# A change to a kernel

A Trainium2 kernel in raw Bass. Each change is traced through the code before it is run; then its result is given, and at the end why.

## The inputs

From the reference program:

~~~python
kernel_name = 'mk_conv_seq_d4_conv_nchw512_r4_b485a4'
~~~

The reference program's inputs, by name, type and shape:

~~~text
x: float32 [2, 128, 16, 16]
L0_conv_gamma: float32 [128]
L0_conv_beta: float32 [128]
L0_conv_wq: float32 [128, 128]
L0_conv_bq: float32 [128]
L0_conv_wk: float32 [128, 128]
L0_conv_bk: float32 [128]
L0_conv_wv: float32 [128, 128]
L0_conv_bv: float32 [128]
L0_conv_wp: float32 [128, 128]
L0_conv_bp: float32 [128]
L1_conv_Wq: float32 [16, 128]
L1_conv_bq: float32 [16]
L1_conv_Wk: float32 [16, 128]
L1_conv_bk: float32 [16]
L1_conv_Wv: float32 [128, 128]
L1_conv_bv: float32 [128]
L1_conv_gamma_pam: float32 [1]
L1_conv_gamma_cam: float32 [1]
L2_conv_Wq: float32 [192, 128]
L2_conv_Wk: float32 [192, 128]
L2_conv_Wv: float32 [128, 128]
L2_conv_Wout: float32 [128, 128]
L2_conv_bout: float32 [128]
L3_conv_norm_g: float32 [128, 1, 1]
L3_conv_q_w: float32 [128, 128]
L3_conv_q_dw: float32 [128, 1, 3, 3]
L3_conv_k_w: float32 [128, 128]
L3_conv_k_dw: float32 [128, 1, 3, 3]
L3_conv_v_w: float32 [128, 128]
L3_conv_v_dw: float32 [128, 1, 3, 3]
L3_conv_out_w: float32 [128, 128]
L3_conv_out_norm_g: float32 [128, 1, 1]
L3_conv_ff_g1: float32 [128, 1, 1]
L3_conv_ff_w1: float32 [256, 128]
L3_conv_ff_g2: float32 [256, 1, 1]
L3_conv_ff_w2: float32 [128, 256]
~~~

## The kernel

This version passes the check below. Parts that the changes do not touch are left out, as marked.

~~~python
import concourse.bass as bass
from concourse import mybir
from contextlib import ExitStack
NB = 2
C = 128
H = W = 16
N = H * W
NT = N // 128
CQ = C // 8
HEADS, D = 8, 16
QUAD = 32
HG = C // QUAD
NG = HEADS // HG
EMB = 64
HID = 2 * C
TAPS = 9
PARTS = 3
PAIRS = C // D
GN_GROUP = 4
EPS_GN, EPS_LN = 1e-6, 1e-5
PACK_A = [("gmean", C),
          ("gamma", 1), ("beta", 1), ("bq0", 1), ("bk0", 1), ("bv0", 1), ("bp0", 1),
# ... lines 23 to 25 left out
FIRST_A = PACK_A[:-5]
PACK_B = [("wqT1", C), ("wkT1", C), ("wvT1", C),
          ("wqx", C), ("wkx", C), ("wqe", C), ("wke", C), ("emb", N), ("headcol", HEADS),
          ("wvx", NG * C), ("wout", C)]
PACK_C = [("w1x1T", 3 * C), ("cmean", C), ("headmask", C), ("outwT", C), ("w1T", HID), ("w2T", HID), ("kdw", TAPS), ("vdw", TAPS)]
def places(pack):
    at, out = 0, {}
    for name, width in pack:
        out[name] = (at, at + width)
        at += width
    return out, at
def build(nc, x, pack_a, pack_b, pack_c, taps, out):
    fp32 = mybir.dt.float32
    ALU = mybir.AluOpType
    ACT = mybir.ActivationFunctionType
    AX = mybir.AxisListType
    with ExitStack() as ctx:
        def sb(name, shape):
            return ctx.enter_context(nc.sbuf_tensor(name, shape, fp32))
        def sb16(name, shape):
            return ctx.enter_context(nc.sbuf_tensor(name, shape, mybir.dt.bfloat16))
        def sem(name):
            return ctx.enter_context(nc.semaphore(name))
        at_a, width_a = places(PACK_A)
        at_b, width_b = places(PACK_B)
        at_c, width_c = places(PACK_C)
        wa, wb, wc = sb("wa", [128, width_a]), sb("wb", [128, width_b]), sb("wc", [128, width_c])
        def A(name):
            return wa[:, at_a[name][0]:at_a[name][1]]
        def B(name):
            return wb[:, at_b[name][0]:at_b[name][1]]
        def K(name):
            return wc[:, at_c[name][0]:at_c[name][1]]
        ident = A("ident")
        tapw = sb("tapw", [128, TAPS * 2 * C])
        convw = sb("convw", [128, TAPS, 2, C])
        wg = sb("wg", [128, 3 * C])
        wpvT = sb("wpvT", [128, C])
        bias0 = sb("bias0", [128, 1])
        gbv = sb("gbv", [128, 1])
        outwc = sb("outwc", [128, C])
        outws = sb("outws", [128, 2])
        w1c = sb("w1c", [128, HID])
        w1g = sb("w1g", [128, HID])
        w2c = sb("w2c", [128, 2, C])
# ... lines 71 to 74 left out
        def per_batch(name, shape):
            return [sb(f"{name}_{b}", shape) for b in range(NB)]
# ... lines 77 to 103 left out
        stacks_dram = [nc.dram_tensor(f"stacks_{n}", (HEADS, D, PAIRS, N), mybir.dt.bfloat16, kind="Internal").ap() for n in "qk"]
# ... lines 105 to 109 left out
        LAG = 3
        p2 = [sb(f"p2_{i}", [128, NT, N]) for i in range(P2_RING)]
        pT2 = [sb(f"pT2_{i}", [128, NT, N]) for i in range(PT2_RING)]
        rb2, o2 = per_batch("rb2", [128, N]), per_batch("o2", [128, N])
        x3, xc3 = per_batch("x3", [128, N]), per_batch("xc3", [128, N])
        st3 = per_batch("st3", [128, 4, NT, 6])
        mv3 = per_batch("mv3", [128, 4, NT, 2])
        ve3 = per_batch("ve3", [128, 4, NT])
        rs3 = per_batch("rs3", [128, 4, NT])
        fsh = [per_batch(f"fsh{dx}", [128, H + 2, W]) for dx in range(3)]
        vacc = sb("vacc", [128, H, W])
        vprod = [p2[n // NT][:, n % NT, :].rearrange("p (h w) -> p h w", h=H) for n in range(TAPS - 1)]
        kacc = per_batch("kacc", [128, 2, H, W])
        kc = per_batch("kc", [128, N])
        nmk, sumk, rsk = per_batch("nmk", [128, 1]), per_batch("sumk", [128, 1]), per_batch("rsk", [128, 2])
        ek, ekT = per_batch("ek", [128, N]), per_batch("ekT", [128, NT, C])
        v3 = per_batch("v3", [128, NT, C])
        mq, sq, rq = (per_batch(n, [128, NT, HEADS]) for n in ("mq", "sq", "rq"))
        qs, eq, qn = (per_batch(n, [128, NT, HEADS, D]) for n in ("qs", "eq", "qn"))
        qT, cm = per_batch("qT", [128, N]), per_batch("cm", [128, C])
# ... lines 130 to 133 left out
        bank = [ctx.enter_context(nc.psum_tensor(f"bank{i}", [128, 512], fp32)) for i in range(8)]
        def tiles(t, n=NT):
            return t[:, :].rearrange("p (t c) -> p t c", t=n)
        LA, LB, LC, LD = (bank[6], bank[4]), (bank[3], bank[7]), (bank[2], bank[0]), (bank[5], bank[1])
        STEPS = NB * HEADS
        def head_of(u):
            b, n = divmod(u, HEADS)
            g, i = divmod(n, HG)
            return b, NG * i + g
        CENTRE_FIRST = [(0, 0), (0, -1)] + [(dy, dx) for dy in (-1, 0, 1) for dx in (-1, 0, 1) if (dy, dx) not in ((0, 0), (0, -1))]
        def tap(name, dy, dx):
            return K(name)[:, 3 * (dy + 1) + dx + 1:3 * (dy + 1) + dx + 2]
        def overlap(dy, dx):
            return ((slice(max(0, -dy), H - max(0, dy)), slice(max(0, -dx), W - max(0, dx))),
                    (slice(max(0, dy), H + min(0, dy)), slice(max(0, dx), W + min(0, dx))))
        NAMES = """a2_in warm_set vec a_in x_in b_in c_in tap_in zeroed mhalf_set wg_done conv_w wpv_p wpv_w bias0_w gbv_w outw_c w1g_w w1c_w
            w2g_w w2m_p w2c_w gin0_d g0_p ve0_d rstd0_d hn0_d q0_p k0_p v0_p q0_d k0_d v0_d s0_p max0_d e0_d
            rs0_d t0_p pT0_d rb0_p rb0_d pv0_p x1_d q1_p k1_p v1_p q1_d k1_d v1_d s1_p max1_d e1_d rsg1_d t1_p
            pT1_d rb1_p rb1_d pv1_p pam_d pamT_p pamT_d cen_p min_d ce_d ceT_p ceT_d co_p x2_d q2_p k2_p v2_p
            q2_d k2_d v2_d s2_p e2_d t2_p pT2e_d pT2o_d pv2_p rs2_d qh2_d rsx2_d f0_d f2_d rb2_p rb2_d o2_d w2_p
            x3_d x3T_p ve3_d rs3_d mean3_p xc3_d rb3_p f_d k3m_d ek_d ekT_p ekT_d v3_d qs_d eq_d qn_d qT_p qT_d
            ctx_p cm_d o3_p th_d s3_d yc_p yT_p ycg_d ve4_d rs4_d rb4_p x4_d x4T_p ve5_d rs5_d h_p h_d ve6_d
# ... lines 156 to 159 left out
        def _(sp):
            sp.dma_start(x0[0][:, :], x[0].rearrange("c h w -> c (h w)")).then_inc(s["x_in"], 16)
            first = at_a[FIRST_A[-1][0]][1]
            sp.dma_start(wa[:, 0:first], pack_a[:, 0:first]).then_inc(s["a_in"], 16)
            sp.dma_start(wa[:, first:width_a], pack_a[:, first:width_a]).then_inc(s["a2_in"], 16)
            sp.dma_start(wb[:, :], pack_b).then_inc(s["b_in"], 16)
            sp.dma_start(wc[:, :], pack_c).then_inc(s["c_in"], 16)
            for n in range(2):
                sp.wait_ge(s["parts_d"], n + 1)
                rows = stacks_dram[n].rearrange("h d j n -> (h d) j n")
                for j in range(0, PAIRS, PARTS):
                    width = min(PARTS, PAIRS - j)
                    src = parts2[n][:, 0:width, :] if n else parts2[n][:, j // PARTS:j // PARTS + 1, :].broadcast_to([128, width, N])
                    sp.dma_start(rows[:, j:j + width, :], src).then_inc(s["spilled"], 16)
            sp.wait_ge(s["spilled"], 16 * 2 * -(-PAIRS // PARTS))
            for g in range(NG):
                for n in range(2):
                    sp.dma_start(stack2[n][:, g::NG, :], stacks_dram[n][g::NG].rearrange("h d j n -> (d j) h n")).then_inc(s[f"stacks{g}_in"], 16)
            for b in range(NB):
                sp.wait_ge(s["y_d"], b + 1)
                sp.dma_start(out[b].rearrange("c h w -> c (h w)"), y[b][:, :]).then_inc(s["stored"], 16)
            sp.wait_ge(s["stored"], 16 * NB)
        @block.gpsimd
        def _(pool):
            nc.gpsimd.memset(mhalf[:, :], -0.5).then_inc(s["mhalf_set"], 1)
            for b in range(NB):
                for dx in range(3):
                    nc.gpsimd.memset(fsh[dx][b][:, :, :], 0.0).then_inc(s["zeroed"], 1)
            pool.wait_ge(s["mhalf_set"], 1)
            def inverse_root(dst, src, ready, done, b, width):
                pool.wait_ge(ready, b + 1)
                nc.gpsimd.tensor_tensor(dst, src, mhalf[:, 0:width], ALU.pow).then_inc(done, 1)
            for b in range(NB):
                inverse_root(sm0[b][:, 2:3], sm0[b][:, 1:2], s["ve0_d"], s["rstd0_d"], b, 1)
            pool.wait_ge(s["wg_done"], 1)
            pool.wait_ge(s["tap_in"], 16)
            for t in range(TAPS):
                nc.gpsimd.tensor_tensor(convw[:, t, :, :].rearrange("p a o -> p (a o)"), wg[:, C:3 * C],
                                        tapw[:, t * 2 * C:(t + 1) * 2 * C], ALU.mult).then_inc(s["conv_w"], 1)
            for u in range(HEADS):
                b, h = head_of(u)
                pool.wait_ge(s["q2_d"], 1)
                nc.gpsimd.tensor_scalar(qh2[:, h, :], q2[b][:, :], B("headcol")[:, h:h + 1], 1.0,
                                        ALU.mult, ALU.mult).then_inc(s["qh2_d"], 1)
            for b in range(NB):
                nc.gpsimd.memset(kacc[b][:, 1, :, :], 0.0).then_inc(s["zeroed"], 1)
            def root(n, ready, done):
                return lambda b: inverse_root(rs3[b][:, n, :], ve3[b][:, n, :], ready, done, b, NT)
            root3, root4 = root(0, s["ve3_d"], s["rs3_d"]), root(1, s["ve4_d"], s["rs4_d"])
            root5, root6 = root(2, s["ve5_d"], s["rs5_d"]), root(3, s["ve6_d"], s["rs6_d"])
            def v_sums(first, last):
                def stage(b):
                    for n in range(first, last):
                        (oy, ox), (iy, ix) = overlap(*CENTRE_FIRST[n])
                        pool.wait_ge(s["vprod_d"], n + 1)
                        if n > 1:
                            pool.wait_ge(s["vsum_d"], n - 1)
                        nc.gpsimd.tensor_add(vacc[:, oy, ox], vacc[:, oy, ox], vprod[n - 1][:, iy, ix]).then_inc(s["vsum_d"], 1)
                return stage
            for stage, b in ((root3, 0), (v_sums(1, 7), 0), (root3, 1), (v_sums(7, TAPS), 0),
                             (root4, 0), (root4, 1), (root5, 0), (root5, 1), (root6, 0), (root6, 1)):
                stage(b)
        @block.scalar
        def _(act):
            act.dma_start(x0[1][:, :], x[1].rearrange("c h w -> c (h w)")).then_inc(s["x_in"], 16)
            act.dma_start(tapw[:, :], taps.partition_broadcast(128)).then_inc(s["tap_in"], 16)
            def exps(b, src, dst, nm, sums, max_d, e_d):
                act.wait_ge(max_d, b + 1)
                for t in range(NT):
                    nc.scalar.activation(dst[b][:, t, :], tiles(src)[:, t, :], ACT.Exp, bias=nm[:, t:t + 1],
                                         accum_out=sums[:, t:t + 1]).then_inc(e_d, 1)
# ... lines 231 to 259 left out
            def head_exps(u):
                b, h = head_of(u)
                act.wait_ge(s["max2_d"], u + 1)
                if u >= P2_RING:
                    act.wait_ge(s["t2_p"], u - P2_RING + 1)
                for t in range(NT):
                    nc.scalar.activation(p2[u % P2_RING][:, t, :], tiles(bank[u % S2_BANKS])[:, t, :], ACT.Exp,
                                         bias=nmax2[b][:, h, t:t + 1], accum_out=sum2[b][:, t, h:h + 1]).then_inc(s["e2_d"], 1)
            def head_evac(u):
                act.wait_ge(s["t2_p"], u + 1)
                if u >= PT2_RING:
                    act.wait_ge(s["pv2_p"], (u - PT2_RING) // HG + 1)
                nc.scalar.activation(pT2[u % PT2_RING][:, :, :], tiles(bank[4 + u % T2_BANKS]), ACT.Copy).then_inc(s["pT2o_d"], 1)
            def rb2_evac(b):
                act.wait_ge(s["rb2_p"], b + 1)
                nc.scalar.activation(rb2[b][:, :], LA[b][:, 0:N], ACT.Copy).then_inc(s["rb2_d"], 1)
            def rs2_widen(b):
                act.wait_ge(s["rs2_d"], b + 1)
                nc.scalar.activation(rsx2[b][:, :, :, :], rsum2[b][:, :, :].unsqueeze(3).broadcast_to([128, NT, HEADS, D]),
                                     ACT.Copy).then_inc(s["rsx2_d"], 1)
            def shift_edges(b):
                act.wait_ge(s["f_d"], b + 1)
                act.wait_ge(s["zeroed"], 3 * NB)
                nc.scalar.activation(fsh[0][b][:, 1:H + 1, 1:W], fsh[1][b][:, 1:H + 1, 0:W - 1], ACT.Copy).then_inc(s["f0_d"], 1)
                nc.scalar.activation(fsh[2][b][:, 1:H + 1, 0:W - 1], fsh[1][b][:, 1:H + 1, 1:W], ACT.Copy).then_inc(s["f2_d"], 1)
            def v_products(first, last):
                def stage(b):
                    act.wait_ge(s["v1x1_p"], 1)
                    act.wait_ge(s["t2_p"], STEPS)
                    for n in range(first, last):
                        dst = vprod[n - 1] if n else vacc[:, :, :]
                        nc.scalar.activation(dst, LC[b][:, 0:N].rearrange("p (h w) -> p h w", h=H), ACT.Copy,
                                             scale=tap("vdw", *CENTRE_FIRST[n])).then_inc(s["vprod_d"], 1)
                return stage
            def q_exp(b):
                act.wait_ge(s["qs_d"], b + 1)
                nc.scalar.activation(eq[b][:, :, :, :], qs[b][:, :, :, :], ACT.Exp).then_inc(s["eq_d"], 1)
            def k_exp(b):
                act.wait_ge(s["k3m_d"], b + 1)
                nc.scalar.activation(ek[b][:, :], kc[b][:, :], ACT.Exp, bias=nmk[b][:, :],
                                     accum_out=sumk[b][:, :]).then_inc(s["ek_d"], 1)
            def ekT_evac(b):
                act.wait_ge(s["ekT_p"], b + 1)
                nc.scalar.activation(ekT[b][:, :, :], tiles(LB[b], 4)[:, 0:NT, :], ACT.Copy).then_inc(s["ekT_d"], 1)
            def v3_evac(b):
                act.wait_ge(s["v3_p"], b + 1)
                nc.scalar.activation(v3[b][:, :, :], tiles(LD[b], 4)[:, 0:NT, :], ACT.Copy).then_inc(s["v3_d"], 1)
            def qT_evac(b):
                act.wait_ge(s["qT_p"], b + 1)
                nc.scalar.activation(qT[b][:, :], LB[b][:, 0:N], ACT.Copy).then_inc(s["qT_d"], 1)
            def o3_tanh(b):
                act.wait_ge(s["o3_p"], b + 1)
                nc.scalar.activation(th[b][:, :], LA[b][:, 0:N], ACT.Tanh, scale=0.5).then_inc(s["th_d"], 1)
            def yc_evac(b):
                act.wait_ge(s["yc_p"], b + 1)
                nc.scalar.activation(ycg[b][:, :], LC[b][:, 0:N], ACT.Copy, scale=A("out_norm_g")).then_inc(s["ycg_d"], 1)
            def gelu_table(b):
                act.wait_ge(s["mhalf_set"], 1)
                nc.scalar.activation(gelu_first[:, :], mhalf[:, 0:1], ACT.Gelu).then_inc(s["table_set"], 1)
            def gelu(b):
                act.wait_ge(s["rs5_d"], b + 1)
                act.wait_ge(s["h_p"], b + 1)
                for t in range(NT):
                    nc.scalar.activation(h3[b][:, t, :], tiles(LD[b])[:, t, :], ACT.Gelu,
                                         scale=rs3[b][:, 2, t:t + 1]).then_inc(s["h_d"], 1)
            def hT_evac(b):
                act.wait_ge(s["hT_p"], b + 1)
                nc.scalar.activation(hT3[b][:, :, :], tiles(LC[b]), ACT.Copy).then_inc(s["hT_d"], 1)
            def rb6_evac(b):
                act.wait_ge(s["rb6_p"], b + 1)
                nc.scalar.activation(rb4[b][:, :], LB[b][:, 0:N], ACT.Copy).then_inc(s["rb6_d"], 1)
            def first_parts(b):
                act.wait_ge(s["q2_d"], NB)
                act.wait_ge(s["k2_d"], NB)
                for n, src in enumerate((q2[1], k2[1])):
                    nc.scalar.activation(parts2[n][:, 0, :], src[:, :], ACT.Copy).then_inc(s["part_d"], 1)
            def second_parts(b):
                for n in range(2):
                    act.wait_ge(s["rest_d"], n + 1)
                    nc.scalar.activation(parts2[n][:, 1, :], rest2[n][:, :], ACT.Copy).then_inc(s["part_d"], 1)
            first_parts(1)
            second_parts(1)
            between = {9: rs2_widen, 11: rb2_evac, 17: shift_edges}
            for u in range(STEPS + LAG):
                if u >= LAG and (u - LAG) % 2:
                    head_evac(u - LAG)
                if u < STEPS:
                    head_exps(u)
                if u in between:
                    between[u](0)
            for stage, b in ((rs2_widen, 1), (v_products(0, 4), 0), (rb2_evac, 1), (v_products(4, TAPS), 0), (k_exp, 0), (ekT_evac, 0),
                             (shift_edges, 1), (q_exp, 0), (qT_evac, 0), (v3_evac, 0),
                             (k_exp, 1), (q_exp, 1), (o3_tanh, 0), (ekT_evac, 1), (v3_evac, 1), (qT_evac, 1), (yc_evac, 0),
                             (o3_tanh, 1), (gelu_table, 1), (yc_evac, 1), (gelu, 0), (hT_evac, 0), (gelu, 1), (hT_evac, 1), (rb6_evac, 0),
                             (rb6_evac, 1)):
                stage(b)
        @block.vector
        def _(dve):
            counts = {}
            def vec_done(name):
                counts.setdefault(name, []).append(sum(len(c) for c in counts.values()) + 1)
            def vec_at(name, nth):
                return counts[name][nth - 1]
            def vec_last(name):
                return counts[name][-1]
# ... lines 365 to 375 left out
            def row_max(b, scores, ready, nm, max_d):
                dve.wait_ge(ready, b + 1)
                nc.vector.tensor_reduce(nm, tiles(scores), AX.X, ALU.max, negate=True).then_inc(max_d, 1)
# ... lines 379 to 387 left out
            for b in range(NB):
                dve.wait_ge(s["vec"], vec_at("mv0", b + 1))
                nc.vector.scalar_tensor_tensor(mv0[b][:, 1:2], mv0[b][:, 0:1], mv0[b][:, 0:1], mv0[b][:, 1:2],
                                               ALU.mult, ALU.add).then_inc(s["gin0_d"], 1)
            for b in range(NB):
                dve.wait_ge(s["g0_p"], b + 1)
# ... lines 394 to 506 left out
            dve.wait_ge(s["vec"], vec_at("outw_sum", 1))
            nc.vector.tensor_scalar(outws[:, 1:2], outws[:, 0:1], -1.0 / C, None, ALU.mult).then_inc(s["vec"], 1)
            vec_done("outw_neg")
            dve.wait_ge(s["vec"], vec_at("outw_neg", 1))
            nc.vector.tensor_scalar_add(outwc[:, :], outwc[:, :], outws[:, 1:2]).then_inc(s["outw_c"], 1)
            def centre_ff_weights(b):
                dve.wait_ge(s["w2m_p"], 1)
                nc.vector.tensor_sub(w1c[:, :], w1g[:, :], bank[3][:, 0:HID]).then_inc(s["w1c_w"], 1)
                for j in range(2):
                    nc.vector.scalar_tensor_tensor(w2c[:, j, :], bank[3][:, HID:HID + C], -0.5, w2g[:, j, :],
                                                   ALU.mult, ALU.add).then_inc(s["w2c_w"], 1)
            def head_max(u):
                b, h = head_of(u)
                dve.wait_ge(s["s2_p"], u + 1)
                nc.vector.tensor_reduce(nmax2[b][:, h, :], tiles(bank[u % S2_BANKS]), AX.X, ALU.max, negate=True).then_inc(s["max2_d"], 1)
            def head_evac(u):
                dve.wait_ge(s["t2_p"], u + 1)
                if u >= PT2_RING:
                    dve.wait_ge(s["pv2_p"], (u - PT2_RING) // HG + 1)
                nc.vector.tensor_copy(pT2[u % PT2_RING][:, :, :], tiles(bank[4 + u % T2_BANKS])).then_inc(s["pT2e_d"], 1)
            def head_sums(b):
                dve.wait_ge(s["e2_d"], NT * HEADS * (b + 1))
                nc.vector.reciprocal(rsum2[b][:, :, :], sum2[b][:, :, :]).then_inc(s["rs2_d"], 1)
            def o2_norm(b):
                dve.wait_ge(s["rb2_d"], b + 1)
                dve.wait_ge(s["pv2_p"], NG * (b + 1))
                nc.vector.tensor_mul(o2[b][:, :], bank[4 * b + 3][:, 0:N], rb2[b][:, :]).then_inc(s["o2_d"], 1)
            def x3_sum(b):
                dve.wait_ge(s["w2_p"], b + 1)
                dve.wait_ge(s["vec"], vec_at("xb2", b + 1))
                nc.vector.tensor_add(x3[b][:, :], LA[b][:, 0:N], xb2[b][:, :]).then_inc(s["x3_d"], 1)
            def x3_stats(b):
                norm_stats(b, 0, lambda t: tiles(LA[b], 4)[:, t, :], s["x3T_p"], s["ve3_d"], b + 1)
                dve.wait_ge(s["mean3_p"], b + 1)
                nc.vector.tensor_sub(xc3[b][:, :], x3[b][:, :], LB[b][:, 0:N]).then_inc(s["xc3_d"], 1)
            def f_norm(b):
                dve.wait_ge(s["rb3_p"], b + 1)
                dve.wait_ge(s["xc3_d"], b + 1)
                dve.wait_ge(s["zeroed"], 3 * (b + 1))
                nc.vector.tensor_mul(fsh[1][b][:, 1:H + 1, :], xc3[b][:, :].rearrange("p (h w) -> p h w", h=H),
                                     LA[b][:, 0:N].rearrange("p (h w) -> p h w", h=H)).then_inc(s["f_d"], 1)
            def k_taps(b, first=0, last=TAPS):
                dve.wait_ge(s["k1x1_p"], b + 1)
                k1x1 = LB[b][:, 0:N].rearrange("p (h w) -> p h w", h=H)
                for n in range(first, last):
                    dy, dx = CENTRE_FIRST[n]
                    (oy, ox), (iy, ix) = overlap(dy, dx)
                    if n == 1:
                        dve.wait_ge(s["zeroed"], 3 * NB + b + 1)
                    if n >= 2:
                        dve.wait_ge(s["vec"], vec_at("ktap", TAPS * b + n - 1))
                    if n == 0:
                        nc.vector.tensor_scalar_mul(kacc[b][:, 0, :, :], k1x1, tap("kdw", dy, dx)).then_inc(s["vec"], 1)
                    else:
                        acc = kacc[b][:, n % 2, oy, ox]
                        nc.vector.scalar_tensor_tensor(acc, k1x1[:, iy, ix], tap("kdw", dy, dx), acc, ALU.mult, ALU.add).then_inc(s["vec"], 1)
                    vec_done("ktap")
                if last < TAPS:
                    return
                dve.wait_ge(s["vec"], vec_at("ktap", TAPS * (b + 1)))
                nc.vector.tensor_add(kc[b][:, :], kacc[b][:, 0, :, :].rearrange("p h w -> p (h w)"),
                                     kacc[b][:, 1, :, :].rearrange("p h w -> p (h w)")).then_inc(s["vec"], 1)
                vec_done("kc")
                dve.wait_ge(s["vec"], vec_at("kc", b + 1))
                nc.vector.tensor_reduce(nmk[b][:, :], kc[b][:, :], AX.X, ALU.max, negate=True).then_inc(s["k3m_d"], 1)
            def k_taps_0(b):
                k_taps(b, 0, 3)
            def k_taps_3(b):
                k_taps(b, 3, 6)
            def k_taps_6(b):
                k_taps(b, 6, TAPS)
            def heads(t, b):
                return t[b][:, :, :].unsqueeze(3).broadcast_to([128, NT, HEADS, D])
            def q_max(b):
                dve.wait_ge(s["q3_p"], b + 1)
                q = tiles(LA[b], 4)[:, 0:NT, :].rearrange("p t (h d) -> p t h d", h=HEADS)
                nc.vector.tensor_reduce(mq[b][:, :, :], q, AX.X, ALU.max).then_inc(s["vec"], 1)
                vec_done("mq")
                dve.wait_ge(s["vec"], vec_at("mq", b + 1))
                nc.vector.tensor_tensor(qs[b][:, :, :, :], q, heads(mq, b), ALU.subtract).then_inc(s["qs_d"], 1)
            def q_norm(b):
                dve.wait_ge(s["eq_d"], b + 1)
                nc.vector.reduce_sum(sq[b][:, :, :], eq[b][:, :, :, :], AX.X).then_inc(s["vec"], 1)
                vec_done("sq")
                dve.wait_ge(s["vec"], vec_at("sq", b + 1))
                nc.vector.reciprocal(rq[b][:, :, :], sq[b][:, :, :]).then_inc(s["vec"], 1)
                vec_done("rq")
                dve.wait_ge(s["vec"], vec_at("rq", b + 1))
                nc.vector.tensor_tensor(qn[b][:, :, :, :], eq[b][:, :, :, :], heads(rq, b), ALU.mult).then_inc(s["qn_d"], 1)
            def k_sums(b):
                dve.wait_ge(s["ek_d"], b + 1)
                nc.vector.reciprocal(rsk[b][:, 0:1], sumk[b][:, :]).then_inc(s["vec"], 1)
                vec_done("rkr")
                dve.wait_ge(s["vec"], vec_at("rkr", b + 1))
                nc.vector.tensor_scalar(rsk[b][:, 1:2], rsk[b][:, 0:1], D ** -0.5, None, ALU.mult).then_inc(s["vec"], 1)
                vec_done("rk")
            def context(b):
                dve.wait_ge(s["ctx_p"], b + 1)
                dve.wait_ge(s["vec"], vec_at("rk", b + 1))
                nc.vector.scalar_tensor_tensor(cm[b][:, :], LC[b][:, 0:C], rsk[b][:, 1:2], K("headmask"),
                                               ALU.mult, ALU.mult).then_inc(s["cm_d"], 1)
            def silu(b):
                dve.wait_ge(s["th_d"], b + 1)
                nc.vector.scalar_tensor_tensor(s3[b][:, :], th[b][:, :], 1.0, LA[b][:, 0:N],
                                               ALU.add, ALU.mult).then_inc(s["s3_d"], 1)
            def y_stats(b):
                norm_stats(b, 1, lambda t: tiles(LD[b], 4)[:, t, :], s["yT_p"], s["ve4_d"], b + 1)
            def x4_sum(b):
                dve.wait_ge(s["rb4_p"], b + 1)
                dve.wait_ge(s["ycg_d"], b + 1)
                nc.vector.tensor_mul(x4a[b][:, :], LB[b][:, 0:N], ycg[b][:, :]).then_inc(s["vec"], 1)
                vec_done("x4a")
                dve.wait_ge(s["vec"], vec_at("x4a", b + 1))
                nc.vector.tensor_add(x4[b][:, :], x4a[b][:, :], x3[b][:, :]).then_inc(s["x4_d"], 1)
            def x4_stats(b):
                norm_stats(b, 2, lambda t: tiles(LA[b], 4)[:, t, :], s["x4T_p"], s["ve5_d"], b + 1)
            def h_stats(b):
                norm_stats(b, 3, lambda t: h3[b][:, t, :], s["h_d"], s["ve6_d"], NT * (b + 1))
            def y_sum(b):
                dve.wait_ge(s["ff_p"], b + 1)
                dve.wait_ge(s["rb6_d"], b + 1)
                nc.vector.tensor_mul(fo[b][:, :], LA[b][:, 0:N], rb4[b][:, :]).then_inc(s["vec"], 1)
                vec_done("fo")
                dve.wait_ge(s["vec"], vec_at("fo", b + 1))
                nc.vector.tensor_add(y[b][:, :], fo[b][:, :], x4[b][:, :]).then_inc(s["y_d"], 1)
            def rests(b):
                for n, src in enumerate((q2[1], k2[1])):
                    dve.wait_ge(s["part_d"], n + 1)
                    nc.vector.tensor_sub(rest2[n][:, :], src[:, :], parts2[n][:, 0, :]).then_inc(s["rest_d"], 1)
            def third_parts(b):
                for n in range(2):
                    dve.wait_ge(s["part_d"], n + 3)
                    nc.vector.tensor_sub(parts2[n][:, 2, :], rest2[n][:, :], parts2[n][:, 1, :]).then_inc(s["parts_d"], 1)
            rests(1)
            between = {0: third_parts, 2: centre_ff_weights, 8: head_sums, 12: o2_norm, 13: x3_sum, 14: x3_stats, 16: f_norm}
            for u in range(STEPS + LAG):
                if u < STEPS:
                    head_max(u)
                if u >= LAG and (u - LAG) % 2 == 0:
                    head_evac(u - LAG)
                if u in between:
                    between[u](0)
            for stage, b in ((head_sums, 1), (k_taps_0, 0), (k_taps_3, 0), (o2_norm, 1), (k_taps_6, 0), (x3_sum, 1), (x3_stats, 1),
                             (k_sums, 0), (f_norm, 1), (q_max, 0), (k_taps_0, 1), (q_norm, 0), (k_taps_3, 1), (k_taps_6, 1), (q_max, 1),
                             (context, 0), (q_norm, 1), (k_sums, 1), (silu, 0), (context, 1), (y_stats, 0), (silu, 1), (x4_sum, 0), (y_stats, 1),
                             (x4_stats, 0), (x4_sum, 1), (x4_stats, 1), (h_stats, 0), (h_stats, 1), (y_sum, 0), (y_sum, 1)):
                stage(b)
        @block.tensor
        def _(pe):
            def spread(dst, rows, width=128):
                return nc.tensor.matmul(dst, rows, ident, start=True, stop=True)
            def transposes(dst, src, done):
                for i in range(NT):
                    for t in range(NT):
                        last = nc.tensor.transpose(tiles(dst)[:, i, t * 128:(t + 1) * 128],
                                                   src[:, t, i * 128:(i + 1) * 128], ident)
                last.then_inc(done, 1)
            def keep_clock(n, dst):
                for _ in range(n):
                    nc.tensor.matmul(dst[:, :], warm[:, 0:128], warm[:, :], start=True, stop=True)
# ... lines 667 to 693 left out
            def weigh(b, p, e_d, t_p, rs, rs_d, rb_p):
                pe.wait_ge(e_d, NT * (b + 1))
                transposes(bank[4 * b], p[b], t_p)
                pe.wait_ge(rs_d, b + 1)
                for t in range(NT):
                    last = spread(bank[4 * b + 1][:, t * 128:(t + 1) * 128], rs[:, t:t + 1].broadcast_to([128, 128]))
                last.then_inc(rb_p, 1)
            def mix(b, dst, v, pT, v_d, pT_d, done):
                pe.wait_ge(v_d, b + 1)
                pe.wait_ge(pT_d, b + 1)
                for i in range(NT):
                    last = nc.tensor.matmul(dst, v[b][:, i, :], pT[b][:, i, :], start=(i == 0), stop=(i == NT - 1))
                last.then_inc(done, 1)
# ... lines 707 to 782 left out
            def head_transposes(u):
                pe.wait_ge(s["e2_d"], NT * (u + 1))
                if u >= T2_BANKS:
                    pe.wait_ge(s["pT2e_d"] if u % 2 == 0 else s["pT2o_d"], (u - T2_BANKS) // 2 + 1)
                transposes(bank[4 + u % T2_BANKS], p2[u % P2_RING], s["t2_p"])
# ... lines 788 to 800 left out
            def keep_1(b):
                keep_clock(2, LC[1][:, :])
            def keep_2(b):
                keep_clock(3, LC[b][:, :])
            def keep_3(b):
                keep_clock(3, LB[b][:, :])
            def last_mix(b):
                group_mix(NG * (b + 1) - 1)
            def column_spread(dst, rows, done):
                for t in range(NT):
                    last = spread(dst[:, t * 128:(t + 1) * 128], rows(t))
                last.then_inc(done, 1)
            def rb2_spread(b):
                pe.wait_ge(s["rsx2_d"], b + 1)
                pe.wait_ge(s["v2_d"], NB)
                column_spread(LA[b], lambda t: rsx2[b][:, t, :, :].rearrange("p h d -> p (h d)"), s["rb2_p"])
            def w2_out(b):
                pe.wait_ge(s["o2_d"], b + 1)
                nc.tensor.matmul(LA[b][:, 0:N], B("wout"), o2[b][:, :], start=True, stop=True).then_inc(s["w2_p"], 1)
            def x3_transposes(b):
                pe.wait_ge(s["x3_d"], b + 1)
                for t in range(NT):
                    last = nc.tensor.transpose(LA[b][:, t * C:(t + 1) * C], x3[b][:, t * 128:(t + 1) * 128], ident)
                last.then_inc(s["x3T_p"], 1)
                nc.tensor.matmul(LB[b][:, 0:N], K("cmean"), x3[b][:, :], start=True, stop=True).then_inc(s["mean3_p"], 1)
            def rb3_spread(b):
                pe.wait_ge(s["rs3_d"], b + 1)
                column_spread(LA[b], lambda t: rs3[b][:, 0, t:t + 1].broadcast_to([128, 128]), s["rb3_p"])
            def k_1x1(b):
                pe.wait_ge(s["f_d"], b + 1)
                nc.tensor.matmul(LB[b][:, 0:N], wg[:, 0:C], fsh[1][b][:, 1:H + 1, :].rearrange("p h w -> p (h w)"),
                                 start=True, stop=True).then_inc(s["k1x1_p"], 1)
            def conv(dst, b, j, which, done):
                pe.wait_ge(s["conv_w"], TAPS)
                for n, (dx, dy) in enumerate((dx, dy) for dx in (1, 0, 2) for dy in range(3)):
                    if dx == 0 and dy == 0:
                        pe.wait_ge(s["f0_d"], b + 1)
                    if dx == 2 and dy == 0:
                        pe.wait_ge(s["f2_d"], b + 1)
                    row = dy + j * (H // NT)
                    last = nc.tensor.matmul(dst[:, j * C:(j + 1) * C], fsh[dx][b][:, row:row + H // NT, :].rearrange("p h w -> p (h w)"),
                                            convw[:, 3 * dy + dx, which, :], start=(n == 0), stop=(n == TAPS - 1))
                if j == NT - 1:
                    last.then_inc(done, 1)
            def conv_q0(b):
                conv(LA[b], b, 0, 0, s["q3_p"])
            def conv_q1(b):
                conv(LA[b], b, 1, 0, s["q3_p"])
            def v_1x1(b):
                nc.tensor.matmul(LC[b][:, 0:N], wg[:, 2 * C:3 * C], fsh[1][b][:, 1:H + 1, :].rearrange("p h w -> p (h w)"),
                                 start=True, stop=True).then_inc(s["v1x1_p"], 1)
            def v_transposes(b):
                pe.wait_ge(s["vsum_d"], TAPS - 1)
                pe.wait_ge(s["pT2o_d"], STEPS // 2)
                for t in range(NT):
                    last = nc.tensor.transpose(LD[b][:, t * C:(t + 1) * C],
                                               vacc[:, t * (H // NT):(t + 1) * (H // NT), :].rearrange("p h w -> p (h w)"), ident)
                last.then_inc(s["v3_p"], 1)
            def conv_v0(b):
                conv(LD[b], b, 0, 1, s["v3_p"])
            def conv_v1(b):
                conv(LD[b], b, 1, 1, s["v3_p"])
            def ek_transposes(b):
                pe.wait_ge(s["ek_d"], b + 1)
                for t in range(NT):
                    last = nc.tensor.transpose(LB[b][:, t * C:(t + 1) * C], ek[b][:, t * 128:(t + 1) * 128], ident)
                last.then_inc(s["ekT_p"], 1)
            def ctx_product(b):
                pe.wait_ge(s["ekT_d"], b + 1)
                pe.wait_ge(s["v3_d"], b + 1)
                for t in range(NT):
                    last = nc.tensor.matmul(LC[b][:, 0:C], ekT[b][:, t, :], v3[b][:, t, :], start=(t == 0), stop=(t == NT - 1))
                last.then_inc(s["ctx_p"], 1)
            def q_transposes(b):
                pe.wait_ge(s["qn_d"], b + 1)
                pe.wait_ge(s["ekT_d"], b + 1)
                for t in range(NT):
                    last = nc.tensor.transpose(LB[b][:, t * 128:(t + 1) * 128],
                                               qn[b][:, t, :, :].rearrange("p h d -> p (h d)"), ident)
                last.then_inc(s["qT_p"], 1)
            def o3_product(b):
                pe.wait_ge(s["cm_d"], b + 1)
                pe.wait_ge(s["qT_d"], b + 1)
                nc.tensor.matmul(LA[b][:, 0:N], cm[b][:, :], qT[b][:, :], start=True, stop=True).then_inc(s["o3_p"], 1)
            def y_products(b):
                pe.wait_ge(s["outw_c"], 1)
                pe.wait_ge(s["s3_d"], b + 1)
                for t in range(NT):
                    last = nc.tensor.matmul(LD[b][:, t * C:(t + 1) * C], s3[b][:, t * 128:(t + 1) * 128], outwc[:, :],
                                            start=True, stop=True)
                last.then_inc(s["yT_p"], 1)
                nc.tensor.matmul(LC[b][:, 0:N], outwc[:, :], s3[b][:, :], start=True, stop=True).then_inc(s["yc_p"], 1)
            def rb4_spread(b):
                pe.wait_ge(s["rs4_d"], b + 1)
                column_spread(LB[b], lambda t: rs3[b][:, 1, t:t + 1].broadcast_to([128, 128]), s["rb4_p"])
            def h_products(b):
                pe.wait_ge(s["x4_d"], b + 1)
                pe.wait_ge(s["w1c_w"], 1)
                for t in range(NT):
                    last = nc.tensor.transpose(LA[b][:, t * C:(t + 1) * C], x4[b][:, t * 128:(t + 1) * 128], ident)
                last.then_inc(s["x4T_p"], 1)
                for t in range(NT):
                    last = nc.tensor.matmul(tiles(LD[b])[:, t, :], x4[b][:, t * 128:(t + 1) * 128], w1c[:, :], start=True, stop=True)
                last.then_inc(s["h_p"], 1)
            def h_transposes(b):
                pe.wait_ge(s["h_d"], NT * (b + 1))
                transposes(LC[b], h3[b], s["hT_p"])
            def ff_product(b):
                pe.wait_ge(s["hT_d"], b + 1)
                for j in range(2):
                    last = nc.tensor.matmul(LA[b][:, 0:N], w2c[:, j, :], hT3[b][:, j, :], start=(j == 0), stop=(j == 1))
                last.then_inc(s["ff_p"], 1)
            def rb6_spread(b):
                pe.wait_ge(s["rs6_d"], b + 1)
                column_spread(LB[b], lambda t: rs3[b][:, 3, t:t + 1].broadcast_to([128, 128]), s["rb6_p"])
            between = {11: rb2_spread, 13: w2_out, 14: x3_transposes, 16: rb3_spread, 17: k_1x1}
            for u in range(STEPS + LAG):
                if u < STEPS:
                    head_scores(u)
                if u > LAG and (u - LAG - 1) % HG == HG - 1:
                    group_mix((u - LAG - 1) // HG)
                if u >= LAG:
                    head_transposes(u - LAG)
                if u in between:
                    between[u](0)
            for stage, b in ((v_1x1, 0), (last_mix, 1), (rb2_spread, 1), (conv_q0, 0), (w2_out, 1), (ek_transposes, 0), (x3_transposes, 1), (conv_q1, 0),
                             (rb3_spread, 1), (k_1x1, 1), (conv_q0, 1), (conv_q1, 1), (v_transposes, 0), (q_transposes, 0),
                             (conv_v0, 1), (ctx_product, 0), (ek_transposes, 1), (conv_v1, 1), (o3_product, 0),
                             (q_transposes, 1), (ctx_product, 1), (y_products, 0), (o3_product, 1), (keep_2, 1), (rb4_spread, 0), (y_products, 1), (h_products, 0),
                             (rb4_spread, 1), (h_transposes, 0), (h_products, 1), (ff_product, 0), (keep_3, 1), (h_transposes, 1),
                             (rb6_spread, 0), (keep_3, 1), (ff_product, 1), (rb6_spread, 1)):
                stage(b)
def _embedding():
    import numpy as np
    f = np.float32
    nf = nt = EMB // 4
    ln_x = np.concatenate([np.array([-2.0], f), np.log2(np.arange(1, H * nf, dtype=f))])
    ln_x = ln_x.reshape(H, nf).T * np.arange(1, nf + 1, dtype=f)[:, None]
    freq = np.stack([np.cos(ln_x), np.sin(ln_x)], axis=1).reshape(2 * nf, H).astype(f)
    k = np.arange(0, nt, dtype=f) + f(0.5)
    xs = np.arange(0, nt * W, dtype=f).reshape(W, nt).T
    theta = (k[:, None] * xs / f(W * nt) * f(6.283185307179586)).astype(f)
    time = np.stack([np.cos(theta), np.sin(theta)], axis=1).reshape(2 * nt, W).astype(f)
    freq = np.broadcast_to(freq[:, :, None], (2 * nf, H, W))
    time = np.broadcast_to(time[:, None, :], (2 * nt, H, W))
    return np.concatenate([freq, time], axis=0).reshape(EMB, N)
def _layout(inputs):
# ... lines 948 to 950 left out
    def pad(w):
        return np.concatenate([w, np.zeros((w.shape[0], C - w.shape[1]), f)], axis=1)
    def head_groups(w):
        o = np.zeros((w.shape[0], NG, HG, NG, D), f)
        for n in range(NG):
            o[:, n, :, n, :] = w.reshape(-1, HG, NG, D)[:, :, n, :]
        return o.reshape(-1, NG * C)
# ... lines 958 to 976 left out
        "w2T": g["L3_conv_ff_w2"].T.reshape(2, C, C).transpose(1, 0, 2).reshape(C, 2 * C),
    }
    def pack(names):
        at, width = places(names)
        o = np.zeros((128, width), f)
        for name, (lo, hi) in at.items():
            a = cols[name].reshape(cols[name].shape[0], hi - lo)
            o[:a.shape[0], lo:hi] = a
        return o
    taps = np.stack([g[f"L3_conv_{n}_dw"].reshape(C, TAPS).T for n in "qv"], axis=1)
    return {"x": g["x"], "pack_a": pack(PACK_A), "pack_b": pack(PACK_B), "pack_c": pack(PACK_C),
            "taps": np.ascontiguousarray(taps.reshape(TAPS * 2 * C))}
def kernel(**inputs):
    import numpy as _np
    import concourse.bacc as _bacc
    from concourse import mybir as _mybir
    from concourse.bass_utils import run_bass_kernel_spmd as _run
    nc = _bacc.Bacc("TRN2", target_bir_lowering=False, num_devices=1)
    arrays, args = {}, []
    for name, a in _layout(inputs).items():
        a = _np.ascontiguousarray(a)
        arrays[f"in_{name}"] = a
        args.append(nc.dram_tensor(f"in_{name}", a.shape, _mybir.dt.from_np(a.dtype), kind="ExternalInput").ap())
    args.append(nc.dram_tensor("out_0", (NB, C, H, W), _mybir.dt.float32, kind="ExternalOutput").ap())
    build(nc, *args)
    return _run(nc, [arrays], core_ids=[0]).results[0]["out_0"]
~~~

## The check

Each version is built for the chip and then run in the instruction-level simulator with its race detector on. The run must end, and the outputs must be finite and agree with the reference within bounds. A version can fail by a data race, a semaphore race, a deadlock, NaN or inf, wrong values, a read of memory that it has not written, or a refusal by the build. The simulator fills memory that was never written with NaN and refuses most reads of bytes that still belong to an earlier tile. The race detector takes semaphore waits and drains, with what follows from them, as order. Queue order serves between TensorE's matmuls and transposes, except in the row-tile case below; on another engine it does not order a compute instruction's write after an earlier compute instruction's read, whatever the distance. It also counts as data races, when nothing orders them, two engines on one PSUM bank and 32-partition quadrant, reads included; two matmuls from different row tiles of one tiling mode into one bank and quadrant; and two Pool instructions in which different Q7 cores both read or both write the same 16 partitions, the cores being counted from each operand's start partition. A wait on an engine's compute instruction covers its earlier compute instructions. Most reads of SBUF or PSUM bytes last written under another tensor's name are refused, padding included.

## Change 1, to the kernel above

~~~diff
--- before.py
+++ after.py
@@ -57,8 +57,8 @@
         def K(name):
             return wc[:, at_c[name][0]:at_c[name][1]]
         ident = A("ident")
-        tapw = sb("tapw", [128, TAPS * 2 * C])
-        convw = sb("convw", [128, TAPS, 2, C])
+        tapw = sb("tapw", [128, TAPS * C])
+        convw = sb("convw", [128, TAPS, C])
         wg = sb("wg", [128, 3 * C])
         wpvT = sb("wpvT", [128, C])
         bias0 = sb("bias0", [128, 1])
@@ -117,7 +117,7 @@
         ve3 = per_batch("ve3", [128, 4, NT])
         rs3 = per_batch("rs3", [128, 4, NT])
         fsh = [per_batch(f"fsh{dx}", [128, H + 2, W]) for dx in range(3)]
-        vacc = sb("vacc", [128, H, W])
+        vacc = per_batch("vacc", [128, H, W])
         vprod = [p2[n // NT][:, n % NT, :].rearrange("p (h w) -> p h w", h=H) for n in range(TAPS - 1)]
         kacc = per_batch("kacc", [128, 2, H, W])
         kc = per_batch("kc", [128, N])
@@ -143,7 +143,7 @@
         CENTRE_FIRST = [(0, 0), (0, -1)] + [(dy, dx) for dy in (-1, 0, 1) for dx in (-1, 0, 1) if (dy, dx) not in ((0, 0), (0, -1))]
         def tap(name, dy, dx):
             return K(name)[:, 3 * (dy + 1) + dx + 1:3 * (dy + 1) + dx + 2]
-        def overlap(dy, dx):
+        def shifted(dy, dx):
             return ((slice(max(0, -dy), H - max(0, dy)), slice(max(0, -dx), W - max(0, dx))),
                     (slice(max(0, dy), H + min(0, dy)), slice(max(0, dx), W + min(0, dx))))
         NAMES = """a2_in warm_set vec a_in x_in b_in c_in tap_in zeroed mhalf_set wg_done conv_w wpv_p wpv_w bias0_w gbv_w outw_c w1g_w w1c_w
@@ -194,8 +194,7 @@
             pool.wait_ge(s["wg_done"], 1)
             pool.wait_ge(s["tap_in"], 16)
             for t in range(TAPS):
-                nc.gpsimd.tensor_tensor(convw[:, t, :, :].rearrange("p a o -> p (a o)"), wg[:, C:3 * C],
-                                        tapw[:, t * 2 * C:(t + 1) * 2 * C], ALU.mult).then_inc(s["conv_w"], 1)
+                nc.gpsimd.tensor_tensor(convw[:, t, :], wg[:, C:2 * C], tapw[:, t * C:(t + 1) * C], ALU.mult).then_inc(s["conv_w"], 1)
             for u in range(HEADS):
                 b, h = head_of(u)
                 pool.wait_ge(s["q2_d"], 1)
@@ -210,13 +209,13 @@
             def v_sums(first, last):
                 def stage(b):
                     for n in range(first, last):
-                        (oy, ox), (iy, ix) = overlap(*CENTRE_FIRST[n])
-                        pool.wait_ge(s["vprod_d"], n + 1)
+                        (oy, ox), (iy, ix) = shifted(*CENTRE_FIRST[n])
+                        pool.wait_ge(s["vprod_d"], TAPS * b + n + 1)
                         if n > 1:
-                            pool.wait_ge(s["vsum_d"], n - 1)
-                        nc.gpsimd.tensor_add(vacc[:, oy, ox], vacc[:, oy, ox], vprod[n - 1][:, iy, ix]).then_inc(s["vsum_d"], 1)
+                            pool.wait_ge(s["vsum_d"], (TAPS - 1) * b + n - 1)
+                        nc.gpsimd.tensor_add(vacc[b][:, oy, ox], vacc[b][:, oy, ox], vprod[n - 1][:, iy, ix]).then_inc(s["vsum_d"], 1)
                 return stage
-            for stage, b in ((root3, 0), (v_sums(1, 7), 0), (root3, 1), (v_sums(7, TAPS), 0),
+            for stage, b in ((root3, 0), (v_sums(1, 7), 0), (root3, 1), (v_sums(7, TAPS), 0), (v_sums(1, TAPS), 1),
                              (root4, 0), (root4, 1), (root5, 0), (root5, 1), (root6, 0), (root6, 1)):
                 stage(b)
         @block.scalar
@@ -284,10 +283,12 @@
                 nc.scalar.activation(fsh[2][b][:, 1:H + 1, 0:W - 1], fsh[1][b][:, 1:H + 1, 1:W], ACT.Copy).then_inc(s["f2_d"], 1)
             def v_products(first, last):
                 def stage(b):
-                    act.wait_ge(s["v1x1_p"], 1)
+                    act.wait_ge(s["v1x1_p"], b + 1)
                     act.wait_ge(s["t2_p"], STEPS)
                     for n in range(first, last):
-                        dst = vprod[n - 1] if n else vacc[:, :, :]
+                        if b and n:
+                            act.wait_ge(s["vsum_d"], n)
+                        dst = vprod[n - 1] if n else vacc[b][:, :, :]
                         nc.scalar.activation(dst, LC[b][:, 0:N].rearrange("p (h w) -> p h w", h=H), ACT.Copy,
                                              scale=tap("vdw", *CENTRE_FIRST[n])).then_inc(s["vprod_d"], 1)
                 return stage
@@ -348,9 +349,9 @@
                 if u in between:
                     between[u](0)
             for stage, b in ((rs2_widen, 1), (v_products(0, 4), 0), (rb2_evac, 1), (v_products(4, TAPS), 0), (k_exp, 0), (ekT_evac, 0),
-                             (shift_edges, 1), (q_exp, 0), (qT_evac, 0), (v3_evac, 0),
-                             (k_exp, 1), (q_exp, 1), (o3_tanh, 0), (ekT_evac, 1), (v3_evac, 1), (qT_evac, 1), (yc_evac, 0),
-                             (o3_tanh, 1), (gelu_table, 1), (yc_evac, 1), (gelu, 0), (hT_evac, 0), (gelu, 1), (hT_evac, 1), (rb6_evac, 0),
+                             (shift_edges, 1), (q_exp, 0), (v_products(0, 5), 1), (qT_evac, 0), (v3_evac, 0), (v_products(5, TAPS), 1),
+                             (k_exp, 1), (q_exp, 1), (ekT_evac, 1), (o3_tanh, 0), (v3_evac, 1), (qT_evac, 1),
+                             (o3_tanh, 1), (gelu_table, 1), (yc_evac, 0), (yc_evac, 1), (gelu, 0), (hT_evac, 0), (gelu, 1), (hT_evac, 1), (rb6_evac, 0),
                              (rb6_evac, 1)):
                 stage(b)
         @block.vector
@@ -550,7 +551,7 @@
                 k1x1 = LB[b][:, 0:N].rearrange("p (h w) -> p h w", h=H)
                 for n in range(first, last):
                     dy, dx = CENTRE_FIRST[n]
-                    (oy, ox), (iy, ix) = overlap(dy, dx)
+                    (oy, ox), (iy, ix) = shifted(dy, dx)
                     if n == 1:
                         dve.wait_ge(s["zeroed"], 3 * NB + b + 1)
                     if n >= 2:
@@ -574,7 +575,9 @@
             def k_taps_3(b):
                 k_taps(b, 3, 6)
             def k_taps_6(b):
-                k_taps(b, 6, TAPS)
+                k_taps(b, 6, 8)
+            def k_taps_8(b):
+                k_taps(b, 8, TAPS)
             def heads(t, b):
                 return t[b][:, :, :].unsqueeze(3).broadcast_to([128, NT, HEADS, D])
             def q_max(b):
@@ -647,9 +650,9 @@
                 if u in between:
                     between[u](0)
             for stage, b in ((head_sums, 1), (k_taps_0, 0), (k_taps_3, 0), (o2_norm, 1), (k_taps_6, 0), (x3_sum, 1), (x3_stats, 1),
-                             (k_sums, 0), (f_norm, 1), (q_max, 0), (k_taps_0, 1), (q_norm, 0), (k_taps_3, 1), (k_taps_6, 1), (q_max, 1),
-                             (context, 0), (q_norm, 1), (k_sums, 1), (silu, 0), (context, 1), (y_stats, 0), (silu, 1), (x4_sum, 0), (y_stats, 1),
-                             (x4_stats, 0), (x4_sum, 1), (x4_stats, 1), (h_stats, 0), (h_stats, 1), (y_sum, 0), (y_sum, 1)):
+                             (k_taps_8, 0), (f_norm, 1), (q_max, 0), (k_sums, 0), (k_taps_0, 1), (q_norm, 0), (k_taps_3, 1), (k_taps_6, 1), (k_taps_8, 1),
+                             (q_max, 1), (context, 0), (q_norm, 1), (k_sums, 1), (context, 1), (silu, 0), (silu, 1), (y_stats, 0), (y_stats, 1),
+                             (x4_sum, 0), (x4_sum, 1), (x4_stats, 0), (x4_stats, 1), (h_stats, 0), (h_stats, 1), (y_sum, 0), (y_sum, 1)):
                 stage(b)
         @block.tensor
         def _(pe):
@@ -830,7 +833,7 @@
                 pe.wait_ge(s["f_d"], b + 1)
                 nc.tensor.matmul(LB[b][:, 0:N], wg[:, 0:C], fsh[1][b][:, 1:H + 1, :].rearrange("p h w -> p (h w)"),
                                  start=True, stop=True).then_inc(s["k1x1_p"], 1)
-            def conv(dst, b, j, which, done):
+            def conv(dst, b, j, done):
                 pe.wait_ge(s["conv_w"], TAPS)
                 for n, (dx, dy) in enumerate((dx, dy) for dx in (1, 0, 2) for dy in range(3)):
                     if dx == 0 and dy == 0:
@@ -839,27 +842,23 @@
                         pe.wait_ge(s["f2_d"], b + 1)
                     row = dy + j * (H // NT)
                     last = nc.tensor.matmul(dst[:, j * C:(j + 1) * C], fsh[dx][b][:, row:row + H // NT, :].rearrange("p h w -> p (h w)"),
-                                            convw[:, 3 * dy + dx, which, :], start=(n == 0), stop=(n == TAPS - 1))
+                                            convw[:, 3 * dy + dx, :], start=(n == 0), stop=(n == TAPS - 1))
                 if j == NT - 1:
                     last.then_inc(done, 1)
             def conv_q0(b):
-                conv(LA[b], b, 0, 0, s["q3_p"])
+                conv(LA[b], b, 0, s["q3_p"])
             def conv_q1(b):
-                conv(LA[b], b, 1, 0, s["q3_p"])
+                conv(LA[b], b, 1, s["q3_p"])
             def v_1x1(b):
                 nc.tensor.matmul(LC[b][:, 0:N], wg[:, 2 * C:3 * C], fsh[1][b][:, 1:H + 1, :].rearrange("p h w -> p (h w)"),
                                  start=True, stop=True).then_inc(s["v1x1_p"], 1)
             def v_transposes(b):
-                pe.wait_ge(s["vsum_d"], TAPS - 1)
+                pe.wait_ge(s["vsum_d"], (TAPS - 1) * (b + 1))
                 pe.wait_ge(s["pT2o_d"], STEPS // 2)
                 for t in range(NT):
                     last = nc.tensor.transpose(LD[b][:, t * C:(t + 1) * C],
-                                               vacc[:, t * (H // NT):(t + 1) * (H // NT), :].rearrange("p h w -> p (h w)"), ident)
+                                               vacc[b][:, t * (H // NT):(t + 1) * (H // NT), :].rearrange("p h w -> p (h w)"), ident)
                 last.then_inc(s["v3_p"], 1)
-            def conv_v0(b):
-                conv(LD[b], b, 0, 1, s["v3_p"])
-            def conv_v1(b):
-                conv(LD[b], b, 1, 1, s["v3_p"])
             def ek_transposes(b):
                 pe.wait_ge(s["ek_d"], b + 1)
                 for t in range(NT):
@@ -923,12 +922,12 @@
                     head_transposes(u - LAG)
                 if u in between:
                     between[u](0)
-            for stage, b in ((v_1x1, 0), (last_mix, 1), (rb2_spread, 1), (conv_q0, 0), (w2_out, 1), (ek_transposes, 0), (x3_transposes, 1), (conv_q1, 0),
-                             (rb3_spread, 1), (k_1x1, 1), (conv_q0, 1), (conv_q1, 1), (v_transposes, 0), (q_transposes, 0),
-                             (conv_v0, 1), (ctx_product, 0), (ek_transposes, 1), (conv_v1, 1), (o3_product, 0),
-                             (q_transposes, 1), (ctx_product, 1), (y_products, 0), (o3_product, 1), (keep_2, 1), (rb4_spread, 0), (y_products, 1), (h_products, 0),
-                             (rb4_spread, 1), (h_transposes, 0), (h_products, 1), (ff_product, 0), (keep_3, 1), (h_transposes, 1),
-                             (rb6_spread, 0), (keep_3, 1), (ff_product, 1), (rb6_spread, 1)):
+            for stage, b in ((v_1x1, 0), (last_mix, 1), (rb2_spread, 1), (conv_q0, 0), (w2_out, 1), (x3_transposes, 1), (conv_q1, 0),
+                             (rb3_spread, 1), (k_1x1, 1), (v_1x1, 1), (ek_transposes, 0), (conv_q0, 1), (v_transposes, 0), (q_transposes, 0), (ctx_product, 0), (conv_q1, 1),
+                             (ek_transposes, 1), (o3_product, 0), (v_transposes, 1),
+                             (q_transposes, 1), (ctx_product, 1), (o3_product, 1), (y_products, 0), (keep_2, 1), (y_products, 1),
+                             (rb4_spread, 0), (rb4_spread, 1), (h_products, 0), (h_products, 1), (h_transposes, 0), (ff_product, 0), (h_transposes, 1),
+                             (rb6_spread, 0), (ff_product, 1), (rb6_spread, 1)):
                 stage(b)
 def _embedding():
     import numpy as np
@@ -983,9 +982,9 @@
             a = cols[name].reshape(cols[name].shape[0], hi - lo)
             o[:a.shape[0], lo:hi] = a
         return o
-    taps = np.stack([g[f"L3_conv_{n}_dw"].reshape(C, TAPS).T for n in "qv"], axis=1)
+    taps = g["L3_conv_q_dw"].reshape(C, TAPS).T
     return {"x": g["x"], "pack_a": pack(PACK_A), "pack_b": pack(PACK_B), "pack_c": pack(PACK_C),
-            "taps": np.ascontiguousarray(taps.reshape(TAPS * 2 * C))}
+            "taps": np.ascontiguousarray(taps.reshape(TAPS * C))}
 def kernel(**inputs):
     import numpy as _np
     import concourse.bacc as _bacc
~~~

### Trace

1. Hunks in order.
 - `tapw`, `convw`: halved to the q taps; `vacc`: one per batch; `overlap` becomes `shifted`.
 - Pool: `convw` product over `wg[:, C:2*C]`; `v_sums` takes batch offsets on `vprod_d` and `vsum_d`; stage `(v_sums(1, TAPS), 1)` added.
 - ACT: `v_products` waits `v1x1_p` at b+1 and `vsum_d` at n, and runs for batch 1; `ekT_evac(1)` and `yc_evac(0)` move.
 - DVE: `k_taps_6` splits, giving `k_taps_8`; the order of `k_sums`, `silu`, `context`, `y_stats`, `x4_sum` changes.
 - PE: `conv` loses `which`; `conv_v0/1` go; `v_transposes` and `v_1x1` run for batch 1; stages reordered, both `keep_3` dropped.
 - Layout: `taps` holds q only.

2. Shapes. `taps = g["L3_conv_q_dw"].reshape(C, TAPS).T` is (9, 128), flattened to 1152, and `tapw` is `[128, TAPS * C]` = 1152 wide. Tap 0 uses columns 0:128, tap 4 512:640, tap 8 1024:1152. Is `wg[:, C:2*C]` the q weight? The old line multiplied `wg[:, C:3*C]` by taps stacked "qv", so q sits at C:2C and v at 2C:3C; `v_1x1` reads `wg[:, 2 * C:3 * C]`. `conv` indexes `convw[:, 3 * dy + dx, :]`, the same tap order. SBUF use shrinks by 9216 bytes per partition and grows by 1024 for the second `vacc`. All operands are fp32 SBUF, which Pool may use.

3. New sharing: batch 1 reuses `vprod[n - 1]`, read by Pool in batch 0. ACT waits `vsum_d` >= n before product n. Pool's batch 0 add n is increment number n: n=1 gives 1, n=4 gives 4, n=8 gives 8. So product 1 of batch 1 waits for add 1, product 8 for add 8. The same wait also orders it after ACT's own batch 0 write, because add n waited `vprod_d` >= n+1. n=0 writes `vacc[1]`, a fresh tensor, and needs no wait.

4. Pool batch 1: n=1 waits `vprod_d` >= 9+1+1 = 11, that is products 0 and 1 of batch 1; n=4 waits 14; n=8 waits 18. The accumulation wait is `8 + n - 1`: n=2 waits 9, the first batch 1 add; n=8 waits 15. Each semaphore has one engine raising it, in program order. The adds at n=1 need `vacc[1]` fully written by product 0, covered by the count 11. `v_transposes(1)` waits `vsum_d` >= 16, the last add. All operands start at partition 0, so each Q7 core stays within its own partitions.

5. Batch 1 PSUM: `v_1x1(1)` writes LC[1], bank 0. Could ACT or DVE still be reading head scores there? `head_transposes(15)` waited `e2_d` >= 32, every exponential, each after its `max2_d`; it precedes `v_1x1(1)` on PE. The lines for `head_scores` are left out, but all score reads are behind that count. The input `fsh[1][1]` is covered by `k_1x1(1)` waiting `f_d` >= 2 directly before.

6. Next writer of bank 0 is `ctx_product(1)`: it waits `v3_d` >= 2, which follows `v3_p` 2, `vsum_d` 16 and `vprod_d` 18, so ACT's nine reads are over. `keep_2(1)` then writes bank 0 whole; `o3_product(1)`, earlier on PE, waited `cm_d` >= 2, after DVE's read in `context(1)`. `y_products(1)` follows on PE. For LC[0], bank 2, `ctx_product(0)` waits `v3_d` >= 1, behind `vprod_d` 9; `y_products(0)` waits `s3_d` 1, and `silu(0)` comes after `context(0)`.

7. LD[1], bank 1: `v_transposes(1)` replaces the convolution. Earlier score reads are behind `e2_d` 32. `v3_evac(1)` reads after `v3_p` 2; `y_products(1)` writes after `ctx_product(1)` waited `v3_d` 2. `h_products(1)` waits `x4_d` 2, and DVE now runs `y_stats(1)` before `x4_sum(1)`. LD[0] closes likewise through `x4_d` 1.

8. LA and LB under the new order. `conv_q0(1)` writes bank 4 after `f_d` 2, past the read in `f_norm(1)`. Its group finishes before `v_transposes(0)`; `conv_q1(1)` starts a new group at columns 128:256, and clearing `has_written` leaves the data of columns 0:128, as the Trainium skill's PSUM page states. `o3_product(b)` overwrites LA[b] after `cm_d`, and `q_max(b)` precedes `context(b)` on DVE. `ek_transposes(0)` overwrites bank 3 after `ek_d` 1, which needs `k3m_d` and so all nine taps. `rb4_spread(1)` waits `rs4_d` 2, downstream of the `qT_d` 2 that `o3_product(1)` waits for.

9. Tap split: does `k_taps_8` keep the chain? n=6 waits `vec_at("ktap", 5)`, tap 4; n=7 waits tap 5; n=8 waits tap 6, same parity of `kacc`. Only `k_taps_8` passes `last == TAPS`, so the final add and `k3m_d` occur once. It is traced before `k_taps_0(1)`, so batch 1 names entries 10 to 18 rightly. `k_sums(b)` still precedes `context(b)`. `norm_stats` is left out; its calls keep the order x3, y, x4, h, batch 0 before 1.

10. Deadlock, first half. `rb3_spread(1)` needs `rs3_d` 2, behind `v_sums(1, 7)` of batch 0, fed by ACT up to `vprod_d` 7. ACT's `rb2_evac(1)` in between needs `rb2_spread(1)`, already early on PE. DVE reaches `x3_stats(1)`, served by `x3_transposes(1)`, then `k_taps_8(0)`, then `f_norm(1)`. `k_exp(0)` frees `ek_transposes(0)`, which PE reaches after `k_1x1(1)` and `v_1x1(1)`; those need `f_d` 2 only. ACT then does `ekT_evac(0)`, `shift_edges(1)`, giving f0/f2 for `conv_q0(1)`, then `q_exp(0)` and `v_products(0, 5)` of batch 1, needing `vsum_d` up to 4. No cycle appears.

11. Second half. `q_transposes(0)` needs `q_norm(0)`, after `k_taps_0(1)`, whose `k1x1_p` 2 is already issued. `ctx_product(0)` needs `v3_evac(0)`, placed before the second group of products. `conv_q1(1)` feeds `q_max(1)`, which DVE does before `context(0)`. ACT waits `ekT_evac(1)` before `o3_tanh(0)`; PE issues `ek_transposes(1)` before `o3_product(0)`, and that product's `cm_d` 1 comes from `context(0)`. `v_transposes(1)` needs ACT products finished before `k_exp(1)`, which they are.

12. Tail: `context(1)` precedes `silu(0)`; its `ctx_p` 2 needs `v3_d` 2 and `ekT_d` 2, and ACT reaches `v3_evac(1)` after `o3_tanh(0)`, served by `o3_product(0)`. `y_products(0)` then gets `s3_d` 1; `yc_evac(0)` after `o3_tanh(1)` and `gelu_table` waits `yc_p` 1. Both `rb4_spread` follow both `y_stats`. `h_products(0)` and `(1)` need `x4_d` 1 and 2, summed before either `x4_stats`. `ff_product(0)` writes LA[0] after `hT_d` 1, behind `rs5_d` 1 and hence `x4_stats(0)`. The two dropped `keep_3` only wrote scratch data. Sequence ends.

13. Values: batch 1 now gets v by 1x1 product, scaled shifts and sums with `vdw`, the form batch 0 already used; `shifted` has the body of `overlap`, and no printed line still calls the old name. The riskiest new access is ACT's overwrite of `vprod`, closed by `act.wait_ge(s["vsum_d"], n)`. The forecast is a pass, with the hidden helpers as the residual doubt.

Verdict before the run: it passes the check (chance of passing: 90 in 100).

### Result

The version passed the check.

## Why change 1 passed

A near version failed with a data race:

~~~text
PsumBankConflict: PSUM bank conflict (core 0): Activation READ(bank0) and the earlier PE WRITE(bank0) both use PSUM bank 0, partitions 0-31, and nothing orders them: the earlier instruction is PE instruction #311 and engine Activation is only synchronized with PE instructions through #308.
Prior Instruction I-1326 :  PE Matmult out=[dt.float32@bank0_set:[[512, 128], [1, 512]]] in=[dt.bfloat16@warm_set:[[512, 128], [1, 512]], dt.bfloat16@warm_set:[[512, 128], [1, 128]]] start_tensor_calc=True stop_tensor_calc=True tile_size=(128, 128) tile_position=(0, 0) 
[cut]
~~~

From that version to this one:

~~~diff
--- before.py
+++ after.py
@@ -926,5 +926,5 @@
                              (rb3_spread, 1), (k_1x1, 1), (v_1x1, 1), (ek_transposes, 0), (conv_q0, 1), (v_transposes, 0), (q_transposes, 0), (ctx_product, 0), (conv_q1, 1),
                              (ek_transposes, 1), (o3_product, 0), (v_transposes, 1),
-                             (q_transposes, 1), (ctx_product, 1), (o3_product, 1), (y_products, 0), (y_products, 1), (keep_2, 1),
+                             (q_transposes, 1), (ctx_product, 1), (o3_product, 1), (y_products, 0), (keep_2, 1), (y_products, 1),
                              (rb4_spread, 0), (rb4_spread, 1), (h_products, 0), (h_products, 1), (h_transposes, 0), (ff_product, 0), (h_transposes, 1),
                              (rb6_spread, 0), (ff_product, 1), (rb6_spread, 1)):
~~~

The most fragile access is `keep_2(1)`. Its three matmuls write all 512 columns of `LC[1]`, which is bank 0, and raise no semaphore, so only its place in the PE list protects neighbouring readers.

Before it, `o3_product(1)` waits `cm_d` at 2, so the DVE read of bank 0 in `context(1)` is over. After it comes `y_products(1)`, whose last matmul writes bank 0 and raises `yc_p`. `yc_evac(1)` waits `yc_p` at 2. A wait on an engine's compute instruction covers its earlier compute instructions (the stated check rule), so this wait covers the three clock matmuls too. The kernel before the change had the same protection.

The near version put `(keep_2, 1)` directly after `(y_products, 1)`. The message fits that exactly: Activation is synchronized through PE #308, likely the `yc_p` matmul, and the three unsignalled matmuls reach #311. The printed PE instruction reads `warm_set` and writes 512 columns of bank 0; the ACT reader is likely `yc_evac(1)`. The PSUM page also calls a TensorE write beside a ScalarE read of one bank and quadrant a collision. The clock matmuls would also overwrite the product itself; not run.

The new `vprod` reuse holds by `act.wait_ge(s["vsum_d"], n)`.

On a chip. No chip run of this version is shown, and a pass in the simulator leaves that open.

The trace in hindsight. The forecast was right. Step 6 decided it: it places `keep_2(1)` after the `cm_d` wait and before `y_products(1)`. It never names the `yc_evac(1)` read or says that `yc_p` covers the unsignalled matmuls; step 13 names `vprod` as the riskiest access instead.

Step 12 is false in "Both `rb4_spread` follow both `y_stats`": `rb4_spread(0)` waits `rs4_d` at 1, which needs only `y_stats(0)`. The pass is unaffected, since it writes `LB[0]` while `y_stats(1)` reads `LD[1]`.

Steps 5, 9 and 12 lean partly on the left-out `head_scores` and `norm_stats`. The pass settles those doubts for the simulator.

To carry over. When reordering stages around clock-keeping matmuls that raise no semaphore, check that the bank's earlier reader is waited for before them, and that a later signalled compute instruction on the same engine stands between them and the next reader, which waits for it.
